# A change to a kernel

A Trainium2 kernel in Tile for eight cores. Each change is traced through the code before it is run; then its result is given, and at the end why.

## The inputs

From the reference program:

~~~python
kernel_name = 'mk_prb_d1_jaxref_r8_12c2d6'
~~~

The reference program's inputs, by name, type and shape, before any split over the cores:

~~~text
L0_attn_hidden_states: bfloat16 [4, 512, 512]
L0_attn_Wq: bfloat16 [4096, 512]
L0_attn_Wk: bfloat16 [1024, 512]
L0_attn_Wv: bfloat16 [1024, 512]
L0_attn_Wo: bfloat16 [512, 4096]
L0_attn_Wg: bfloat16 [4096, 512]
L0_attn_Win: bfloat16 [32, 512]
L0_attn_dt_bias: bfloat16 [32]
L0_attn_A_log_bias: bfloat16 [32]
L0_attn_gnorm_w: bfloat16 [128]
L0_ffn_router_w: bfloat16 [512, 16]
L0_ffn_router_b: bfloat16 [16]
L0_ffn_router_bias: bfloat16 [16]
L0_ffn_ew1: bfloat16 [16, 512, 128]
L0_ffn_eb1: bfloat16 [16, 128]
L0_ffn_ew2: bfloat16 [16, 512, 128]
L0_ffn_eb2: bfloat16 [16, 128]
L0_ffn_ew3: bfloat16 [16, 128, 512]
L0_ffn_eb3: bfloat16 [16, 512]
L0_ffn_sw1: bfloat16 [512, 256]
L0_ffn_sb1: bfloat16 [256]
L0_ffn_sw2: bfloat16 [512, 256]
L0_ffn_sb2: bfloat16 [256]
L0_ffn_sw3: bfloat16 [256, 512]
L0_ffn_sb3: bfloat16 [512]
~~~

## The kernel

This version passes the check below.

~~~python
import ml_dtypes
import numpy as np
import concourse.bass as bass
from concourse import mybir
from concourse.libnrt import PhysicalAddress
from concourse.replica_groups import get_dma_mask_from_physical, logical_to_physical_core_id
BF = mybir.dt.bfloat16
F32 = mybir.dt.float32
I32 = mybir.dt.int32
ALU = mybir.AluOpType
ACT = mybir.ActivationFunctionType
AX = mybir.AxisListType
GROUP = [list(range(8))]
def input_shard_spec():
    seq = ("core_a", "core_b")
    a = "L0_attn_"
    f = "L0_ffn_"
    return {
        a + "hidden_states": (seq, None, None),
        a + "Wq": ("hbm", None),
        a + "Wk": ("hbm", None),
        a + "Wv": ("hbm", None),
        a + "Wg": ("hbm", None),
        a + "Win": ("hbm", None),
        a + "dt_bias": ("hbm",),
        a + "A_log_bias": ("hbm",),
        a + "Wo": (None, "hbm"),
        f + "ew1": ("hbm", None, None),
        f + "ew2": ("hbm", None, None),
        f + "ew3": ("hbm", None, None),
        f + "eb1": ("hbm", None),
        f + "eb2": ("hbm", None),
        f + "eb3": ("hbm", None),
        f + "sw1": (None, "hbm"),
        f + "sw2": (None, "hbm"),
        f + "sb1": ("hbm",),
        f + "sb2": ("hbm",),
        f + "sw3": ("hbm", None),
    }
def _tables():
    inv = 1.0 / 10000.0 ** (np.arange(0, 128, 2, dtype=np.float32) / 128)
    ang = np.arange(512, dtype=np.float32)[None, :] * inv[:, None]
    cos = np.concatenate([np.cos(ang), np.cos(ang)], 0)
    sin = np.concatenate([np.sin(ang), -np.sin(ang)], 0)
    ident = np.eye(128, dtype=np.float32)
    ones = np.ones((128, 128), np.float32)
    mask = np.where(np.arange(128)[None, :] >= np.arange(128)[:, None], 0.0, -1e30).astype(np.float32)
    hot = np.zeros((128, 16, 16), np.float32)
    for h in range(16):
        hot[:, h, h] = 1.0 / 128
    sel = np.zeros((128, 16, 128), np.float32)
    for h in range(16):
        for r in (0, 32, 64):
            sel[r + h, h, :] = 1.0
    idt = np.concatenate([ident, np.arange(128, dtype=np.float32)[:, None], np.tile(np.arange(8, 0, -1, dtype=np.float32), (128, 1))], 1)
    spread = np.zeros((128, 128), np.float32)
    for h in range(16):
        spread[h, h::16] = 1.0
    step = np.zeros((128, 4, 128), np.float32)
    spare = [r for r in range(128) if r >= 96 or r % 32 >= 16]
    for b, r in enumerate(spare):
        if b < 68:
            sel[r, :, b + 1:] = 1.0
            step[r, :, b] = -1e30
    for r in range(116, 128):
        step[r, (r - 116) % 4, :] = 1.0
    ca = np.concatenate([ident, ones, mask, hot.reshape(128, -1), spread], 1)
    cb = np.concatenate([cos, sin], 1)
    return [t.astype(ml_dtypes.bfloat16) for t in (ca, cb, np.concatenate([sel.reshape(128, -1), step.reshape(128, -1)], 1))] + [idt]
def kernel(tc, ins, outs):
    nc = tc.nc
    out = outs[0]
    I = {k.replace("L0_attn_", "").replace("L0_ffn_", ""): v for k, v in ins.items()}
    ca_np, cb_np, sel_np, id_np = _tables()
    ca_d = nc.inline_tensor(ca_np, name="ca_tab")
    cb_d = nc.inline_tensor(cb_np, name="cb_tab")
    sel_d = nc.inline_tensor(sel_np, name="sel_tab")
    id_d = nc.inline_tensor(id_np, name="id_tab")
    pid = nc.sync.partition_id()
    half = pid % 2
    NOSYNC = mybir.DependencyInfo(mybir.DependencyClass.NoSync, mybir.DependencyReason.DATA)
    sp_last = [None]
    def sp(ins_):
        if sp_last[0] is not None:
            tc.add_manual_dep(ins_.ins, sp_last[0].ins.name, NOSYNC, reason="sp order")
        sp_last[0] = ins_
        return ins_
    phase = {"ln": [], "silu": [], "ln2": []}
    def act(ph, *a, **k):
        ins_ = nc.scalar.activation(*a, **k)
        if ph == "silu":
            prev = phase["ln"] if not phase["silu"] else phase["silu"][:1]
        elif ph == "ln2":
            prev = phase["silu"] if not phase["ln2"] else phase["ln2"][:1]
        else:
            prev = phase["ln"][:1]
        for p in prev:
            tc.add_manual_dep(ins_.ins, p.ins.name, NOSYNC, reason="act table order")
        phase[ph].append(ins_)
        return ins_
    with (
        tc.tile_pool(name="const", bufs=1) as cp,
        tc.tile_pool(name="ov", bufs=1) as ov,
        tc.tile_pool(name="work", bufs=2) as wp,
        tc.tile_pool(name="psmm", bufs=3, space=bass.MemoryType.PSUM) as pmm,
        tc.tile_pool(name="pssc", bufs=2, space=bass.MemoryType.PSUM) as psc,
        tc.tile_pool(name="psy", bufs=2, space=bass.MemoryType.PSUM) as psy,
        tc.tile_pool(name="pso", bufs=1, space=bass.MemoryType.PSUM) as pso,
    ):
        def mm_tile(dt=F32, shape=(128, 512)):
            return pmm.tile(list(shape), dt, tag="mm", name="mm")
        x = cp.tile([128, 4, 512], BF, name="x")
        xv = I["hidden_states"][0].rearrange("(t p) d -> p t d", p=128)
        nc.scalar.dma_start(out=x[:, 1], in_=xv[:, 1])
        for t in (0, 2, 3):
            sp(nc.sync.dma_start(out=x[:, t], in_=xv[:, t]))
        identt = cp.tile([128, 128], BF, name="identt")
        nc.scalar.dma_start(out=identt[:], in_=ca_d[:, 0:128])
        ld0 = nc.scalar.preload_act_table_set("natural_log_exp_and_others")
        phase["ln"].append(ld0)
        ident = identt[:]
        onef = cp.tile([128, 1], F32, name="onef")
        nc.vector.memset(onef[:], 1.0)
        eps = cp.tile([128, 1], F32, name="eps")
        nc.vector.memset(eps[:], 1e-5)
        warm = cp.tile([128, 512], BF, name="warm")
        nc.vector.memset(warm[:], 0.0)
        wps = pso.tile([128, 512], F32, tag="o", name="wps")
        for i in range(9):
            nc.tensor.matmul(wps[:], warm[:, 0:128], warm[:], start=True, stop=True)
        ca = cp.tile([128, 640], BF, name="ca")
        ones, mask = (ca[:, 128 * i:128 * i + 128] for i in range(2))
        spread = ca[0:16, 512:640]
        hot = ca[:, 256:512].rearrange("p (h m) -> p h m", h=16)
        WinT = cp.tile([128, 4, 16], BF, name="WinT")
        WkT = ov.tile([128, 4, 512], BF, name="WkT", offset=40960)
        sp(nc.sync.dma_start_transpose(out=WkT[:], in_=I["Wk"][:, :]))
        sp(nc.sync.dma_start_transpose(out=WinT[:], in_=I["Win"][:, :]))
        dtb = cp.tile([16, 2], BF, name="dtb")
        nc.gpsimd.dma_start(out=dtb[:, 0:1], in_=I["dt_bias"][:].unsqueeze(1))
        nc.gpsimd.dma_start(out=dtb[:, 1:2], in_=I["A_log_bias"][:].unsqueeze(1))
        cb = cp.tile([128, 1024], BF, name="cb")
        cosT, sinS = cb[:, 0:512], cb[:, 512:1024]
        idf = cp.tile([128, 137], F32, name="idf")
        nc.gpsimd.dma_start(out=idf[:], in_=id_d[:, :])
        one8 = cp.tile([1, 8], F32, name="one8")
        nc.vector.memset(one8[:], 1.0)
        rw = cp.tile([128, 4, 16], BF, name="rw")
        nc.gpsimd.dma_start(out=rw[:], in_=I["router_w"][:, :].rearrange("(k p) e -> p k e", p=128))
        rb = cp.tile([128, 2, 16], BF, name="rb")
        nc.gpsimd.dma_start(out=rb[:, 0, :], in_=I["router_b"][:].partition_broadcast(128))
        nc.gpsimd.dma_start(out=rb[:, 1, :], in_=I["router_bias"][:].partition_broadcast(128))
        nc.gpsimd.dma_start(out=ca[:], in_=ca_d[:, 128:768])
        nc.gpsimd.dma_start(out=cb[:], in_=cb_d[:, :])
        xT = ov.tile([128, 4, 512], BF, name="xT", offset=36864)
        sp(nc.sync.dma_start_transpose(out=xT[:], in_=I["hidden_states"][0]))
        WvT = ov.tile([128, 4, 512], BF, name="WvT", offset=45056)
        sp(nc.sync.dma_start_transpose(out=WvT[:], in_=I["Wv"][:, :]))
        WqT = []
        WgT = []
        WoT = []
        def load_t(lst, name, g, pool, src, **k):
            t = pool.tile([128, 4, 512], BF, name=f"{name}{g}", **k)
            sp(nc.sync.dma_start_transpose(out=t[:], in_=src))
            lst.append(t)
        for g in range(2):
            load_t(WqT, "WqT", g, ov, I["Wq"][g * 512:(g + 1) * 512, :], offset=g * 4096)
        w1 = ov.tile([128, 9, 4, 128], BF, name="w1", offset=61440)
        w2 = ov.tile([128, 9, 4, 128], BF, name="w2", offset=70656)
        w3 = cp.tile([128, 8, 512], BF, name="w3")
        w3c = cp.tile([128, 512], BF, name="w3c")
        spl = []
        def late_loads(spl):
            spl[0]()
            load_t(WqT, "WqT", 2, ov, I["Wq"][1024:1536, :], offset=8192)
            spl[1]()
            load_t(WqT, "WqT", 3, ov, I["Wq"][1536:2048, :], offset=12288)
            for t, s in ((w1, "sw1"), (w2, "sw2")):
                sp(nc.sync.dma_start(out=t[:, 8], in_=I[s][:, :].rearrange("(k p) i -> p k i", p=128)))
            sp(nc.sync.dma_start(out=w3c[:], in_=I["sw3"][:, :]))
        G3 = cp.tile([128, 512], BF, name="G3")
        nc.gpsimd.dma_start(out=G3[:], in_=sel_d[:, 2048:2560])
        sel = cp.tile([128, 2048], BF, name="sel")
        nc.gpsimd.dma_start(out=sel[0:116, :], in_=sel_d[0:116, 0:2048])
        sel3 = sel[:].rearrange("p (h j) -> p h j", h=16)
        brow = cp.tile([3, 128], BF, name="brow")
        nc.gpsimd.dma_start(out=brow[0:1, :], in_=I["sb1"][:].unsqueeze(0))
        nc.gpsimd.dma_start(out=brow[1:2, :], in_=I["sb2"][:].unsqueeze(0))
        nc.gpsimd.dma_start(out=brow[2:3, :], in_=I["gnorm_w"][:].unsqueeze(0))
        eb1r = cp.tile([8, 128], BF, name="eb1r")
        nc.gpsimd.dma_start(out=eb1r[:], in_=I["eb1"][:, :])
        eb2r = cp.tile([8, 128], BF, name="eb2r")
        nc.gpsimd.dma_start(out=eb2r[:], in_=I["eb2"][:, :])
        eb3a = cp.tile([9, 512], BF, name="eb3a")
        nc.gpsimd.dma_start(out=eb3a[0:8, :], in_=I["eb3"][:, :])
        nc.gpsimd.dma_start(out=eb3a[8:9, :], in_=I["sb3"][:].unsqueeze(0))
        onerow = cp.tile([128, 128], F32, name="onerow")
        nc.vector.memset(onerow[:], 1.0)
        gl = cp.tile([9, 512], BF, name="gl")
        nc.vector.memset(gl[:], 0.5)
        st = cp.tile([128, 4, 6], F32, name="st")
        mv = cp.tile([128, 4, 2], F32, name="mv")
        rs = cp.tile([128, 4], F32, name="rs")
        nm = cp.tile([128, 4], F32, name="nm")
        xn = ov.tile([128, 4, 512], BF, name="xn", offset=32768)
        xnT = cp.tile([128, 4, 512], BF, name="xnT")
        tail = []
        def dummies(n):
            for _ in range(n):
                nc.tensor.matmul(wps[:], warm[:, 0:128], warm[:], start=True, stop=True)
        order = []
        pe = []
        tp = {}
        def chain(i, to=order):
            if to:
                tc.add_manual_dep(i.ins, to[-1].ins.name, NOSYNC, reason="start order")
            to.append(i)
            return i
        def stats(t):
            chain(nc.vector.bn_stats(out=st[:, t], in_=x[:, t]))
        def aggr(t):
            chain(nc.vector.bn_aggr(out=mv[:, t], in_=st[:, t]))
            chain(act("ln", rs[:, t:t + 1], mv[:, t, 1:2], ACT.Ln, bias=eps[:, 0:1]), tail)
            chain(act("ln", rs[:, t:t + 1], rs[:, t:t + 1], ACT.Exp, scale=-0.5), tail)
        def normed(t, n):
            last = chain(nc.vector.tensor_scalar(out=xn[:, t], in0=x[:, t], scalar1=mv[:, t, 0:1], scalar2=rs[:, t:t + 1], op0=ALU.subtract, op1=ALU.mult))
            tp[t] = mm_tile(BF, (128, 4, 128)) if t < 3 else psy.tile([128, 4, 128], BF, tag="y", name="tp3")
            for k in range(4):
                chain(nc.tensor.transpose(tp[t][:, k], xn[:, t, k * 128:(k + 1) * 128], ident), pe)
            for _ in range(n):
                chain(nc.tensor.matmul(wps[:], warm[:, 0:128], warm[:], start=True, stop=True), pe)
            return last
        def evac(t):
            if t == 2:
                chain(nc.vector.tensor_copy(out=xnT[:, :, t * 128:(t + 1) * 128], in_=tp[t][:]))
            else:
                chain(nc.scalar.activation(xnT[:, :, t * 128:(t + 1) * 128], tp[t][:], ACT.Copy), tail)
        stats(0)
        stats(1)
        aggr(0)
        aggr(1)
        stats(2)
        normed(0, 1)
        aggr(2)
        stats(3)
        normed(1, 2)
        aggr(3)
        evac(0)
        evac(1)
        normed(2, 2)
        lastcp = normed(3, 2)
        evac(2)
        evac(3)
        def proj(ps, lhs, rhs):
            for k in range(4):
                mm = nc.tensor.matmul(ps, lhs(k), rhs(k), start=(k == 0), stop=(k == 3))
            return mm
        def after(ins_, prev):
            tc.add_manual_dep(ins_.ins, prev.ins.name, NOSYNC, reason="start order")
            return ins_
        Win2 = cp.tile([128, 4, 2, 16], BF, name="Win2")
        after(nc.vector.tensor_copy(out=Win2[:], in_=WinT[:].unsqueeze(2).to_broadcast([128, 4, 2, 16])), lastcp)
        dbp = psy.tile([128, 2], F32, tag="y", name="dbp")
        nc.tensor.matmul(dbp[:], spread, dtb[:], start=True, stop=True)
        dtbf = cp.tile([128, 2], F32, name="dtbf")
        after(nc.vector.tensor_copy(out=dtbf[:], in_=dbp[:]), lastcp)
        zp = psy.tile([128, 128], F32, tag="y", name="zp")
        for c in range(4):
            proj(zp[32 * c:32 * c + 32, :], lambda k: Win2[:, k].rearrange("p a h -> p (a h)"), lambda k: xnT[:, k, c * 128:(c + 1) * 128])
        def dtile(name, i):
            return ov.tile([128, 128], F32, name=name, offset=49152 + 512 * i)
        nA = cp.tile([128, 1], F32, name="nA")
        after(act("ln", nA[:], dtbf[:, 1:2], ACT.Exp), tail[-1])
        z = dtile("z", 0)
        nc.vector.tensor_scalar(out=z[:], in0=zp[:], scalar1=dtbf[:, 0:1], scalar2=None, op0=ALU.add)
        za = dtile("za", 1)
        nc.vector.scalar_tensor_tensor(out=za[:], in0=z[:], scalar=-1.0, in1=z[:], op0=ALU.mult, op1=ALU.min)
        act("ln", za[:], za[:], ACT.Exp)
        act("ln", za[:], za[:], ACT.Ln, bias=1.0)
        dt = dtile("dt", 2)
        nc.vector.scalar_tensor_tensor(out=dt[:], in0=z[:], scalar=0.0, in1=za[:], op0=ALU.max, op1=ALU.add)
        gg = dtile("gg", 3)
        nc.vector.tensor_scalar(out=gg[:], in0=dt[:], scalar1=nA[:, 0:1], scalar2=-1.0, op0=ALU.mult, op1=ALU.mult)
        G = dtile("G", 4)
        nc.vector.tensor_tensor_scan(out=G[:], data0=onerow[:], data1=gg[:], initial=0.0, op0=ALU.mult, op1=ALU.add)
        ld = dtile("ld", 5)
        nc.vector.tensor_scalar(out=ld[:], in0=dt[:], scalar1=1e-30, scalar2=None, op0=ALU.max)
        act("ln", ld[:], ld[:], ACT.Ln)
        nc.vector.tensor_tensor(out=ld[:], in0=ld[:], in1=G[:], op=ALU.subtract)
        lp = ov.tile([128, 3, 128], BF, name="lp", offset=49152 + 512 * 10)
        lres = ld
        for part_ in range(3):
            nc.vector.tensor_copy(out=lp[:, part_], in_=lres[:])
            if part_ < 2:
                lr = dtile(f"lres{part_}", 12 + part_)
                nc.vector.tensor_tensor(out=lr[:], in0=lres[:], in1=lp[:, part_], op=ALU.subtract)
                lres = lr
        res = G
        for part_ in range(3):
            gh = ov.tile([128, 128], BF, name=f"gh{part_}", offset=49152 + 512 * 6 + 256 * part_)
            nc.vector.tensor_copy(out=gh[:], in_=res[:])
            for c in range(4):
                nc.vector.tensor_copy(out=G3[32 * part_:32 * part_ + 16, c * 128:(c + 1) * 128], in_=gh[32 * c:32 * c + 16, :])
            if part_ < 2:
                nres = dtile(f"res{part_}", 8 + part_)
                nc.vector.tensor_tensor(out=nres[:], in0=res[:], in1=gh[:], op=ALU.subtract)
                res = nres
        eg16 = cp.tile([128, 128], BF, name="eg16")
        act("ln", eg16[:], G[:], ACT.Exp)
        ldd = nc.dram_tensor("ld_dram", [3, 4, 32, 128], BF)
        spl.append(lambda: sp(nc.sync.dma_start(out=ldd[:, :, :, :].rearrange("l c h j -> (c h) l j"), in_=lp[:])))
        spl.append(lambda: sp(nc.sync.dma_start(out=sel3[116:128, :, :], in_=ldd[:, :, :, :].rearrange("l c h j -> (l c) h j")[:, 0:16, :])))
        late_loads(spl)
        egd = nc.dram_tensor("eg_dram", [4, 32, 128], BF)
        sp(nc.sync.dma_start(out=egd[:, :, :].rearrange("c h i -> (c h) i"), in_=eg16[:]))
        eG = ov.tile([128, 3, 16, 128], BF, name="eG", offset=32768)
        def tied(ins_, prev):
            return after(ins_, prev) if ins_.ins.engine == mybir.EngineType.DVE else ins_
        def rope(ps, dst, adder, mul=nc.vector):
            nc.scalar.activation(dst, ps[:], ACT.Copy)
            t1 = wp.tile([128, 512], BF, name="t1", tag="t1", bufs=3)
            tied(mul.tensor_tensor(out=t1[:], in0=dst, in1=cosT, op=ALU.mult), router_end)
            t2 = wp.tile([128, 512], BF, name="t2", tag="t2", bufs=3)
            tied(mul.tensor_tensor(out=t2[0:64], in0=dst[64:128], in1=sinS[64:128], op=ALU.mult), router_end)
            tied(mul.tensor_tensor(out=t2[64:128], in0=dst[0:64], in1=sinS[0:64], op=ALU.mult), router_end)
            adder.tensor_tensor(out=dst, in0=t1[:], in1=t2[:], op=ALU.add)
        kT = cp.tile([128, 4, 512], BF, name="kT")
        ktok = cp.tile([128, 4, 3, 128], BF, name="ktok")
        vt = cp.tile([128, 4, 512], BF, name="vt")
        kps = [mm_tile() for _ in range(3)] + [psc.tile([128, 512], F32, tag="sc", name="kp")]
        for hf in range(2):
            fs = slice(hf * 256, hf * 256 + 256)
            for g in range(4):
                proj(kps[g][:, fs], lambda k: WkT[:, k, g * 128:(g + 1) * 128], lambda k: xnT[:, k, fs])
        lg = psy.tile([128, 4, 16], F32, tag="y", name="lg")
        for t in range(4):
            proj(lg[:, t], lambda k: xT[:, k, t * 128:(t + 1) * 128], lambda k: rw[:, k, :])
        csp = psy.tile([128, 16], F32, tag="y", name="csp")
        proj(csp[:], lambda k: ones, lambda k: rw[:, k, :])
        cs = cp.tile([128, 16], F32, name="cs")
        nc.vector.tensor_copy(out=cs[:], in_=csp[:])
        L = cp.tile([128, 4, 16], F32, name="L")
        rbf = cp.tile([128, 2, 16], F32, name="rbf")
        nc.vector.tensor_scalar(out=nm[:], in0=mv[:, :, 0], scalar1=-1.0, scalar2=None, op0=ALU.mult)
        nc.vector.tensor_copy(out=rbf[:], in_=rb[:])
        for t in range(4):
            nc.vector.scalar_tensor_tensor(out=L[:, t], in0=cs[:], scalar=nm[:, t:t + 1], in1=lg[:, t], op0=ALU.mult, op1=ALU.add)
            nc.vector.scalar_tensor_tensor(out=L[:, t], in0=L[:, t], scalar=rs[:, t:t + 1], in1=rbf[:, 0], op0=ALU.mult, op1=ALU.add)
        r4 = cp.tile([128, 4], F32, name="r4")
        nc.vector.tensor_reduce(out=r4[:], in_=L[:], axis=AX.X, op=ALU.max)
        bc4 = lambda t: t.unsqueeze(2).to_broadcast([128, 4, 16])
        nc.vector.tensor_tensor(out=L[:], in0=L[:], in1=bc4(r4[:]), op=ALU.subtract)
        act("ln", L[:], L[:], ACT.Exp)
        nc.vector.tensor_reduce(out=r4[:], in_=L[:], axis=AX.X, op=ALU.add)
        nc.vector.reciprocal(out=r4[:], in_=r4[:])
        S = cp.tile([128, 4, 16], F32, name="S")
        nc.vector.tensor_tensor(out=S[:], in0=L[:], in1=bc4(r4[:]), op=ALU.mult)
        nc.vector.tensor_tensor(out=S[:], in0=S[:], in1=rbf[:, 1].unsqueeze(1).to_broadcast([128, 4, 16]), op=ALU.add)
        gm = cp.tile([128, 4, 4], F32, name="gm")
        nc.vector.tensor_reduce(out=gm[:], in_=S[:].rearrange("p t (g e) -> p (t g) e", g=4), axis=AX.X, op=ALU.max)
        mx = cp.tile([128, 4, 2], F32, name="mx")
        mn = cp.tile([128, 4, 2], F32, name="mn")
        nc.vector.tensor_tensor(out=mx[:], in0=gm[:, :, 0:2], in1=gm[:, :, 2:4], op=ALU.max)
        nc.vector.tensor_tensor(out=mn[:], in0=gm[:, :, 0:2], in1=gm[:, :, 2:4], op=ALU.min)
        th = cp.tile([128, 4, 2], F32, name="th")
        nc.vector.tensor_tensor(out=th[:, :, 0], in0=mx[:, :, 0], in1=mx[:, :, 1], op=ALU.min)
        nc.vector.tensor_tensor(out=th[:, :, 1], in0=mn[:, :, 0], in1=mn[:, :, 1], op=ALU.max)
        nc.vector.tensor_tensor(out=th[:, :, 0], in0=th[:, :, 0], in1=th[:, :, 1], op=ALU.max)
        kp = cp.tile([128, 4, 4], F32, name="kp")
        nc.vector.tensor_tensor(out=kp[:], in0=gm[:], in1=th[:, :, 0:1].to_broadcast([128, 4, 4]), op=ALU.is_lt)
        nc.vector.tensor_scalar(out=kp[:], in0=kp[:], scalar1=-1e30, scalar2=None, op0=ALU.mult)
        Sm = cp.tile([128, 4, 16], F32, name="Sm")
        nc.vector.tensor_tensor(out=Sm[:].rearrange("p t (g e) -> p (t g) e", g=4), in0=S[:].rearrange("p t (g e) -> p (t g) e", g=4),
                                in1=kp[:].rearrange("p t g -> p (t g)").unsqueeze(2).to_broadcast([128, 16, 4]), op=ALU.add)
        m8 = cp.tile([128, 4, 8], F32, name="m8")
        for t in range(4):
            nc.vector.max(out=m8[:, t], in_=Sm[:, t])
        nc.vector.tensor_tensor(out=Sm[:], in0=Sm[:], in1=m8[:, :, 1:2].to_broadcast([128, 4, 16]), op=ALU.is_ge)
        nc.vector.tensor_tensor(out=S[:], in0=S[:], in1=Sm[:], op=ALU.mult)
        gp = psy.tile([16, 512], F32, tag="y", name="gp")
        for t in range(4):
            nc.tensor.transpose(gp[:, t * 128:(t + 1) * 128], S[:, t], idf[:, 0:128])
        gT = cp.tile([16, 512], BF, name="gT")
        act("ln", gT[:], gp[:], ACT.Copy)
        cnp = psy.tile([1, 64], F32, tag="y", name="cnp")
        nc.tensor.matmul(cnp[:], onef[:], Sm[:].rearrange("p t e -> p (t e)"), start=True, stop=True)
        gd = nc.dram_tensor("gate_dram", [16, 512], BF)
        for g in range(2):
            load_t(WgT, "WgT", g, ov, I["Wg"][g * 512:(g + 1) * 512, :], offset=16384 + g * 4096)
        sp(nc.sync.dma_start(out=eG[:], in_=egd[1:4, 0:16, :].partition_broadcast(128)))
        sp(nc.sync.dma_start(out=gd[:, :], in_=gT[:]))
        key = cp.tile([1, 8], F32, name="key")
        kf = cp.tile([1, 8], F32, name="kf")
        ki = cp.tile([1, 16], I32, name="ki")
        idx = cp.tile([1, 8], F32, name="idx")
        dhalf = nc.vector.partition_id() % 2
        nc.vector.tensor_reduce(out=kf[:], in_=cnp[:].rearrange("p (t e) -> p e t", t=4)[:, bass.ds(dhalf * 8, 8), :], axis=AX.X, op=ALU.add)
        nc.vector.tensor_scalar(out=kf[:], in0=kf[:], scalar1=0.5, scalar2=8.0, op0=ALU.is_gt, op1=ALU.mult)
        nc.vector.tensor_tensor(out=kf[:], in0=kf[:], in1=idf[0:1, 129:137], op=ALU.add)
        nc.vector.max(out=key[:], in_=kf[:])
        nc.vector.tensor_scalar(out=kf[:], in0=key[:], scalar1=-1.0, scalar2=16.0, op0=ALU.mult, op1=ALU.add)
        nc.vector.tensor_scalar(out=idx[:], in0=kf[:], scalar1=7.5, scalar2=-8.0, op0=ALU.is_gt, op1=ALU.mult)
        nc.vector.tensor_tensor(out=idx[:], in0=idx[:], in1=kf[:], op=ALU.add)
        nc.vector.tensor_copy(out=ki[:, 8:16], in_=idx[:])
        router_end = nc.vector.tensor_copy(out=ki[:, 0:8], in_=key[:])
        _, which = nc.values_load_multi_w_load_instructions(
            ki[0:1, 8:16], engines=(mybir.EngineType.SP,), min_val=0, max_val=7,
            skip_runtime_bounds_check_because="a permutation of 0..7")
        gb = ov.tile([128, 8, 512], BF, name="gb", offset=45056)
        def load_slot(e):
            i = which[e]
            sp(nc.sync.dma_start(out=w1[:, e], in_=I["ew1"][bass.ds(i, 1), :, :].rearrange("e (k p) i -> p (e k) i", p=128)))
            sp(nc.sync.dma_start(out=w2[:, e], in_=I["ew2"][bass.ds(i, 1), :, :].rearrange("e (k p) i -> p (e k) i", p=128)))
            sp(nc.sync.dma_start(out=gb[:, e], in_=gd[bass.ds(half * 8 + i, 1), :].rearrange("e t -> (e t)").partition_broadcast(128)))
            sp(nc.sync.dma_start(out=w3[:, e], in_=I["ew3"][bass.ds(i, 1), :, :].rearrange("e i d -> i (e d)")))
        for e in range(4):
            load_slot(e)
            if e == 1:
                sp(nc.sync.dma_start(out=gl[0:8, :], in_=gd[bass.ds(half * 8, 8), :]))
        for g in range(2, 4):
            load_t(WgT, "WgT", g, ov, I["Wg"][g * 512:(g + 1) * 512, :], offset=16384 + g * 4096)
        for e in range(4, 8):
            load_slot(e)
        for g in range(4):
            load_t(WoT, "WoT", g, cp, I["Wo"][:, g * 512:(g + 1) * 512])
        for g in range(4):
            rope(kps[g], kT[:, g, :], nc.gpsimd, nc.gpsimd if g < 1 else nc.vector)
        for t in range(4):
            ps = mm_tile()
            proj(ps[:], lambda k: xnT[:, k, t * 128:(t + 1) * 128], lambda k: WvT[:, k, :])
            nc.scalar.activation(vt[:, t], ps[:], ACT.Copy)
        Pd = cp.tile([128, 4, 16, 128], BF, name="Pd")
        q = cp.tile([128, 16, 512], BF, name="q")
        def q_head(h):
            g = h // 4
            ps = mm_tile() if h < 14 else psy.tile([128, 512], F32, tag="y", name="ps")
            proj(ps[:], lambda k: WqT[g][:, k, (h % 4) * 128:(h % 4 + 1) * 128], lambda k: xnT[:, k, :])
            rope(ps, q[:, h, :], nc.vector if h % 4 == 3 else nc.gpsimd)
        def decay(h):
            gbp = psc.tile([128, 512], F32, tag="sc", name="gbp")
            nc.tensor.matmul(gbp[:], sel3[:, h, :], G3[:], start=True, stop=False)
            nc.tensor.matmul(gbp[:].rearrange("p (c i) -> p c i", c=4)[:, :, 68:128], ident, mask[:, 68:128].unsqueeze(1).to_broadcast([128, 4, 60]), start=False, stop=True)
            act("ln", Pd[:, :, h, :], gbp[:].rearrange("p (c i) -> p c i", c=4), ACT.Exp)
        bp = psy.tile([128, 3], BF, tag="y", name="bp")
        nc.tensor.transpose(bp[:], brow[:], ident[0:3, 0:3])
        bc = cp.tile([128, 18], F32, name="bc")
        gnw = cp.tile([128, 1], F32, name="gnw")
        nc.vector.tensor_copy(out=bc[:, 16:18], in_=bp[:, 0:2])
        nc.vector.tensor_copy(out=gnw[:], in_=bp[:, 2:3])
        gnc = gnw[:, 0:1]
        pick = cp.tile([8, 8], BF, name="pick")
        def pick_slots():
            ip = psy.tile([8, 8], F32, tag="y", name="ip")
            nc.tensor.matmul(ip[:], one8[:], idx[:], start=True, stop=True)
            nc.vector.tensor_scalar(out=pick[:], in0=ip[:], scalar1=idf[0:8, 128:129], scalar2=None, op0=ALU.is_equal)
        def bias_slots():
            bsp = psy.tile([128, 2, 8], F32, tag="y", name="bsp")
            for i, b in enumerate((eb1r, eb2r)):
                nc.tensor.matmul(bsp[:, i], b[:], pick[:], start=True, stop=True)
            nc.vector.tensor_copy(out=bc[:, 0:16], in_=bsp[:].rearrange("p a e -> p (a e)"))
        def hidden(e, act_, u, fill=lambda: None):
            b1c, b2c = (e, 8 + e) if e < 8 else (16, 17)
            p1 = mm_tile()
            proj(p1[:], lambda k: w1[:, e, k, :], lambda k: xnT[:, k, :])
            fill()
            s1 = wp.tile([128, 512], BF, name="s1", tag="s1")
            for hf in range(2):
                fs = slice(hf * 256, hf * 256 + 256)
                act_(s1[:, fs], p1[:, fs], ACT.Silu, bias=bc[:, b1c:b1c + 1])
                if e < 8:
                    nc.vector.tensor_tensor(out=s1[:, fs], in0=s1[:, fs], in1=gb[:, e, fs], op=ALU.mult)
                p2 = mm_tile(F32, (128, 256))
                proj(p2[:], lambda k: w2[:, e, k, :], lambda k: xnT[:, k, fs])
                nc.vector.scalar_tensor_tensor(out=u[:, fs], in0=p2[:], scalar=bc[:, b2c:b2c + 1], in1=s1[:, fs], op0=ALU.add, op1=ALU.mult)
        def down():
            for c in range(4):
                nc.tensor.matmul(acc[c][:], u8[:, c * 128:(c + 1) * 128], w3c[:], start=False, stop=False)
        def shared_hidden():
            ld1 = nc.scalar.preload_act_table_set("silu_and_others")
            for p in phase["ln"]:
                tc.add_manual_dep(ld1.ins, p.ins.name, NOSYNC, reason="act table order")
            phase["silu"].append(ld1)
            hidden(8, lambda *a, **k: act("silu", *a, **k), u8)
        u8 = cp.tile([128, 512], BF, name="u8")
        dnext = 0
        for h in range(16):
            want = min(16, max(0, ((h - 2) * 4) // 3 + 1))
            while dnext < want:
                decay(dnext)
                dnext += 1
            q_head(h)
            if h == 5:
                pick_slots()
            if h == 13:
                bias_slots()
                shared_hidden()
                ET = mybir.EngineType
                _, used = nc.values_load_multi_w_load_instructions(
                    ki[0:1, 0:8], engines=(ET.PE, ET.Activation, ET.DVE), min_val=1, max_val=16,
                    skip_runtime_bounds_check_because="a key of 1..16")
            if h >= 8 and h % 2 == 0:
                g = h // 2 - 4
                tp = mm_tile(BF, (128, 3, 128))
                for c in range(3):
                    nc.tensor.transpose(tp[:, c], kT[:, g, c * 128:(c + 1) * 128], ident)
                nc.scalar.activation(ktok[:, g], tp[:], ACT.Copy)
        sg = ov.tile([128, 16, 512], BF, name="sg", offset=0)
        yg = sg
        def gate(h):
            ps = mm_tile()
            mm = proj(ps[:], lambda k: WgT[h // 4][:, k, (h % 4) * 128:(h % 4 + 1) * 128], lambda k: xnT[:, k, :])
            act("silu", sg[:, h, :], ps[:], ACT.Silu)
            return mm
        acc = [psc.tile([128, 512], F32, tag="sc", name="acc"), psc.tile([128, 512], F32, tag="sc", name="acc"),
               psy.tile([128, 512], F32, tag="y", name="acc"), psy.tile([128, 512], F32, tag="y", name="acc")]
        for c in range(4):
            nc.tensor.matmul(acc[c][:], gl[:, c * 128:(c + 1) * 128], eb3a[:], start=True, stop=False)
        def slots(e):
            with tc.If(used[e] > 8):
                hidden(e, nc.scalar.activation, u8, down)
                nc.vector.tensor_copy(out=w3c[:], in_=w3[:, e, :])
                if e < 7:
                    slots(e + 1)
        slots(0)
        gate(0)
        gend = gate(1)
        for c in range(4):
            fin = nc.tensor.matmul(acc[c][:], u8[:, c * 128:(c + 1) * 128], w3c[:], start=False, stop=True)
            after(fin, gend)
        base = [ov.tile([128, 512], F32, name=f"base{c}", offset=45056 + 2048 * c) for c in range(4)]
        for c in range(4):
            nc.vector.scalar_tensor_tensor(out=base[c][:], in0=x[:, c], scalar=0.5, in1=acc[c][:], op0=ALU.mult, op1=ALU.add)
        St = ov.tile([128, 4, 2, 512], BF, name="St", offset=53248)
        def attn(g, c, late=False):
            cl = slice(c * 128, (c + 1) * 128)
            hs = slice(4 * g, 4 * g + 4)
            sc = psc.tile([128, 4, 128], F32, tag="sc", name="sc")
            nc.tensor.matmul(sc[:], kT[:, g, cl], q[:, hs, cl], start=True, stop=True)
            Pm = wp.tile([128, 4, 128], BF, name="Pm", tag="Pm")
            nc.vector.tensor_tensor(out=Pm[:], in0=sc[:], in1=Pd[:, c, hs, :], op=ALU.mult)
            if c < 3:
                xw = wp.tile([128, 4, 128], BF, name="xw", tag="xw")
                nc.gpsimd.tensor_tensor(out=xw[:], in0=vt[:, c, g * 128:(g + 1) * 128].unsqueeze(1).to_broadcast([128, 4, 128]),
                                        in1=Pd[:, c, hs, 127:128].to_broadcast([128, 4, 128]), op=ALU.mult)
                cps = mm_tile()
                nc.tensor.matmul(cps[:], ktok[:, g, c, :], xw[:].rearrange("p h e -> p (h e)"), start=True, stop=True)
                new, old = St[:, g, c % 2], St[:, g, (c + 1) % 2]
                if c == 0:
                    nc.scalar.activation(new, cps[:], ACT.Copy)
                else:
                    sd = wp.tile([128, 4, 128], BF, name="sd", tag="sd")
                    nc.gpsimd.tensor_tensor(out=sd[:], in0=old.rearrange("p (h e) -> p h e", h=4),
                                            in1=eG[:, c - 1, hs, 127:128].to_broadcast([128, 4, 128]), op=ALU.mult)
                    nc.vector.tensor_tensor(out=new, in0=cps[:], in1=sd[:].rearrange("p h e -> p (h e)"), op=ALU.add)
            yp = psy.tile([128, 4, 128], F32, tag="y", name="yp")
            nc.tensor.matmul(yp[:], vt[:, c, g * 128:(g + 1) * 128], Pm[:], start=True, stop=(c == 0))
            if c > 0:
                old = St[:, g, (c + 1) % 2]
                qd = wp.tile([128, 4, 128], BF, name="qd", tag="qd")
                nc.vector.tensor_tensor(out=qd[:], in0=q[:, hs, cl], in1=eG[:, c - 1, hs, :], op=ALU.mult)
                for j in range(4):
                    nc.tensor.matmul(yp[:, j], old[:, j * 128:(j + 1) * 128], qd[:, j, :], start=False, stop=(j == 3))
            nc.scalar.activation(q[:, hs, cl], yp[:], ACT.Square)
            if late:
                nc.vector.scalar_tensor_tensor(out=sg[:, hs, cl], in0=yp[:], scalar=gnc, in1=sg[:, hs, cl], op0=ALU.mult, op1=ALU.mult)
                return
            ysb = wp.tile([128, 4, 128], BF, name="ysb", tag="ysb")
            nc.scalar.activation(ysb[:], yp[:], ACT.Copy, scale=gnc)
            nc.vector.tensor_tensor(out=sg[:, hs, cl], in0=ysb[:], in1=sg[:, hs, cl], op=ALU.mult)
        every = [ov.tile([128, 8, 512], BF, name=f"every{c}", offset=(16384, 24576, 61440, 69632)[c]) for c in range(4)]
        part = [cp.tile([128, 512], BF, name=f"part{c}") for c in range(4)]
        def scale(c, g0=0, g1=4):
            cl = slice(c * 128, (c + 1) * 128)
            for g in range(g0, g1):
                hs = slice(4 * g, 4 * g + 4)
                if True:
                    ss = mm_tile(F32, (128, 4, 128))
                    nc.tensor.matmul(ss[:], ones, q[:, hs, cl], start=True, stop=True)
                    lnw = wp.tile([128, 4, 128], F32, name="lnw", tag="lnw")
                    act("ln2", lnw[:], ss[:], ACT.Ln, bias=eps[:, 0:1], scale=1.0 / 128)
                    rsw = wp.tile([128, 4, 128], BF, name="rsw", tag="rsw")
                    act("ln2", rsw[:], lnw[:], ACT.Exp, scale=-0.5)
                    nc.vector.tensor_tensor(out=yg[:, hs, cl], in0=rsw[:], in1=sg[:, hs, cl], op=ALU.mult)
        ops = {}
        def project(c, lo, hi, h0=0, h1=16):
            cl = slice(c * 128, (c + 1) * 128)
            if h0 == 0:
                ops[c, lo] = psc.tile([128, 512], F32, tag="sc", name="op") if c == 3 else pso.tile([128, 512], F32, tag="o", name="op")
            op = ops[c, lo]
            for h in range(h0, h1):
                nc.tensor.matmul(op[:, 0:hi - lo], yg[:, h, cl], WoT[h // 4][:, h % 4, lo:hi], start=(h == 0), stop=(h == 15))
            if h1 == 16:
                return nc.vector.tensor_tensor(out=part[c][:, lo:hi], in0=op[:, 0:hi - lo], in1=base[c][:, lo:hi], op=ALU.add)
        def exchange(c, lo, hi, sem):
            cl = slice(c * 128, (c + 1) * 128)
            ev = every[c][:].rearrange("p r f -> p (r f)")[:, 8 * lo:8 * hi].rearrange("p (r f) -> p r f", r=8)
            for arm in tc.SwitchCoreId([mybir.EngineType.Pool], n=128):
                me = arm.logical
                r = me % 8
                phys = [logical_to_physical_core_id(me - r + t) for t in (r, 0)]
                dst = PhysicalAddress.from_phys(phys[1])
                cc.remote_dma(ev[:, r, :], part[c][:, lo:hi], remote_sem=sem, pid=dst.pnc, routing_id=dst.rid,
                              dma_engine_mask=get_dma_mask_from_physical(*phys))
                if r == 0:
                    total = sum(
                        get_dma_mask_from_physical(logical_to_physical_core_id(me + t), phys[0]).bit_count() for t in range(8))
                    cc.wait_inc(sem, total, acquire=[ev])
        def recv(c, lo, hi, prev):
            cl = slice(c * 128, (c + 1) * 128)
            ev = every[c][:].rearrange("p r f -> p (r f)")[:, 8 * lo:8 * hi].rearrange("p (r f) -> p r f", r=8)
            e2 = ev.rearrange("p (s t) f -> p s t f", t=2)
            add = nc.vector.tensor_tensor(out=e2[:, :, 0], in0=e2[:, :, 0], in1=e2[:, :, 1], op=ALU.add)
            if prev is not None:
                after(add, prev)
            nc.sync.dma_start(out=out[:, cl, lo:hi].rearrange("s p d -> p s d"), in_=e2[:, :, 0])
        z_d = nc.inline_tensor(np.zeros((1, 4096), ml_dtypes.bfloat16), name="z_tab")
        def run(plan):
            for step in plan.split():
                if step[0] == "g":
                    gate(int(step[1:]))
                elif step[0] == "A":
                    attn(int(step[1]), int(step[2]), True)
                elif step[0] == "a":
                    attn(int(step[1]), int(step[2]))
                else:
                    scale(int(step[1]), int(step[2]), int(step[3]))
        run("g2 g3 a00 g4 a01 g5 g6 g7 a10 g8 a11 g9 a02 g10 g11 a20 g12 a12 g13 a21 a03 g14 a22 g15")
        for c in (2, 3, 0, 1):
            sp(nc.sync.dma_start(out=every[c][:].rearrange("p r f -> p (r f)"), in_=z_d[0, :].partition_broadcast(128)))
        ld2 = nc.scalar.preload_act_table_set("natural_log_exp_and_others")
        for p in phase["silu"]:
            tc.add_manual_dep(ld2.ins, p.ins.name, NOSYNC, reason="act table order")
        phase["ln2"].append(ld2)
        run("A30 s001 A31 s012 A13 s023 A32 s034")
        project(0, 0, 512, 0, 12)
        run("s101 A23 s112")
        project(0, 0, 512, 12, 16)
        with tc.collective(replica_groups=GROUP, shared_outs=[t[:] for t in every], sems=5) as cc:
            exchange(0, 0, 512, cc.sems[0])
            run("A33 s123 s134")
            p1 = project(1, 0, 512)
            run("s202 s224")
            exchange(1, 0, 512, cc.sems[1])
            recv(0, 0, 512, p1)
            run("s302")
            p2 = project(2, 0, 512)
            exchange(2, 0, 512, cc.sems[2])
            run("s324")
            recv(1, 0, 512, p2)
            p3 = project(3, 0, 256)
            exchange(3, 0, 256, cc.sems[3])
            p4 = project(3, 256, 512)
            exchange(3, 256, 512, cc.sems[4])
            recv(2, 0, 512, p3)
            recv(3, 0, 256, p4)
            recv(3, 256, 512, None)
~~~

## The check

Each version is built for the chip and then run in the instruction-level simulator with its race detector on. The run must end, and the outputs must be finite and agree with the reference within bounds. A version can fail by a data race, a semaphore race, a deadlock, NaN or inf, wrong values, a read of memory that it has not written, or a refusal by the build. The simulator fills memory that was never written with NaN and refuses most reads of bytes that still belong to an earlier tile. Tile gives a tile its slot at its first write; tiles of one tag take their slots in the order in which the code first writes them, while other ready work may be reordered; a deadlock over slots is found when the kernel is built. The race detector takes semaphore waits and drains, with what follows from them, as order. Queue order serves between TensorE's matmuls and transposes, except in the row-tile case below; on another engine it does not order a compute instruction's write after an earlier compute instruction's read, whatever the distance. It also counts as data races, when nothing orders them, two engines on one PSUM bank and 32-partition quadrant, reads included; two matmuls from different row tiles of one tiling mode into one bank and quadrant; and two Pool instructions in which different Q7 cores both read or both write the same 16 partitions, the cores being counted from each operand's start partition. A wait on an engine's compute instruction covers its earlier compute instructions. Most reads of SBUF or PSUM bytes last written under another tensor's name are refused, padding included.

## Change 1, to the kernel above

~~~diff
--- before.py
+++ after.py
@@ -624,16 +624,16 @@
                     attn(int(step[1]), int(step[2]))
                 else:
                     scale(int(step[1]), int(step[2]), int(step[3]))
-        run("g2 g3 a00 g4 a01 g5 g6 g7 a10 g8 a11 g9 a02 g10 g11 a20 g12 a12 g13 a21 a03 g14 a22 g15")
+        run("g2 g3 a00 g4 a01 g5 a02 g6 a03 g7 a10 g8 a11 g9 a12 g10 a20 g11 a21 g12 a13 g13 a22 g14 a23 g15")
         for c in (2, 3, 0, 1):
             sp(nc.sync.dma_start(out=every[c][:].rearrange("p r f -> p (r f)"), in_=z_d[0, :].partition_broadcast(128)))
         ld2 = nc.scalar.preload_act_table_set("natural_log_exp_and_others")
         for p in phase["silu"]:
             tc.add_manual_dep(ld2.ins, p.ins.name, NOSYNC, reason="act table order")
         phase["ln2"].append(ld2)
-        run("A30 s001 A31 s012 A13 s023 A32 s034")
+        run("A30 s001 A31 s012 s023 A32 s034")
         project(0, 0, 512, 0, 12)
-        run("s101 A23 s112")
+        run("s101 s112")
         project(0, 0, 512, 12, 16)
         with tc.collective(replica_groups=GROUP, shared_outs=[t[:] for t in every], sems=5) as cc:
             exchange(0, 0, 512, cc.sems[0])
~~~

### Trace

1. The diff, in order.
   - Hunk a, first plan string: a02 and a03 move ahead of a10, and a12, a13, a20, a21, a22 move relative to the gates. a13 and a23 now take the non-late path. It touches `sg`, `q`, `St`, and tags sc, y, mm, Pm, xw, sd, qd, ysb.
   - Hunk b: `A13` leaves the plan after `ld2`.
   - Hunk c: `A23` leaves the plan between `s101` and `s112`.

2. Coverage of attn calls. The new first plan holds a00 a01 a02 a03, a10 a11 a12 a13, a20 a21 a22 a23. The later plans hold A30, A31, A32 and, inside the collective, A33. That is 16 pairs, each once. Gates: 0 and 1 run before the plan and g2 to g15 in it, so 16 heads, each once. Nothing is lost or doubled.

3. State order. `new, old = St[:, g, c % 2], St[:, g, (c + 1) % 2]`. For g=0, c=0 writes slot 0, c=1 reads 0 and writes 1, c=2 reads 1 and writes 0, c=3 reads slot 0. Each group still runs c=0,1,2,3 in program order: a20, a21, a22, a23 for g=2 and a10, a11, a12, a13 for g=1. The recurrence reads written halves, and reuse of slot 0 at c=2 follows c=1's reads in traced order.

4. Do a13 and a23 on the other path use anything illegal? They now run `nc.scalar.activation(ysb[:], yp[:], ACT.Copy, scale=gnc)` and then a Vector multiply of `ysb` with `sg` in SBUF. One input is PSUM on ScalarE, none on Pool, and `ysb` is written before it is read. The algebra is the late form with one bf16 rounding. ScalarE's Copy is in every table set by the Trainium skill's page "ScalarE: Activation LUTs", so the earlier place before `ld2` needs no other table.

5. Scale calls. `scale(c, g0, g1)` reads `q[:, hs, cl]` squares and `sg[:, hs, cl]`. s012 needs a10, s023 needs a20, s034 needs A30; s101, s112 need a01, a11; s324 needs a23 and A33. All precede. The removed A13 and A23 took no wait with them: s302 still follows a13.

6. Gates against attention: which heads does each attn read of `sg`? `hs = slice(4 * g, 4 * g + 4)`, and the last line is `nc.vector.tensor_tensor(out=sg[:, hs, cl], in0=ysb[:], in1=sg[:, hs, cl], op=ALU.mult)`. Its operand must already hold gates 4g to 4g+3, each from `act("silu", sg[:, h, :], ps[:], ACT.Silu)`.
   - g=0: heads 0 to 3; gates 0, 1, g2, g3 come before a00. Covered.
   - g=1: heads 4 to 7; g4, g5, g6, g7 come before a10. Covered.
   - g=2: heads 8 to 11; the string reads "g8 a11 g9 a12 g10 a20 g11". At a20 only 8, 9 and 10 exist. Gate 11 is traced after it.
   - g=3: g12, g13, g14, g15 all precede A30. Covered.
   The old string had "g10 g11 a20", which supplied head 11.

7. Could reordering place gate 11 ahead of a20's multiply? Dependencies follow traced accesses: the multiply reads and writes `sg[:, 8:12, 0:128]`, and gate 11 writes `sg[:, 11, :]` afterwards, overlapping it. That makes a write after read and a write after write, so gate 11 is held behind the multiply, never pulled ahead.

8. What do the bytes hold? `sg` sits at offset 0, 1024 bytes per head, so head 11 columns 0:128 occupy 11264 to 11519 per partition. `WqT2` was loaded at `offset=8192` with 4096 bytes, 8192 to 12287. It wrote these bytes last. No line writes `sg` head 11 under the name `sg` before a20: `yg = sg` is only an alias, written by scale later. So the multiply reads bytes last written under another tensor's name, which is refused. They are finite bf16 weights, not untouched memory, so NaN is not the natural symptom.

9. Even if the read went through, gate 11 would then overwrite head 11 of chunk 0, discarding y for it; wrong values would follow only after the refused read.

10. Remaining places: pso, psc and psy tiles keep their bufs and first-write order per tag; the exchange, `wait_inc` and zero-fill lines are unchanged. No lock over slots shows up.

11. Weighing: the missing gate 11 at a20 is on every schedule and every core. It is met when the Vector multiply of a20 reads `sg` head 11, before the collective and before any output. The forecast is a refused read of another tile's bytes.

Verdict before the run: it reads memory that it has not written, or goes out of bounds (chance of passing: 3 in 100).

### Result

The version read memory that it had not written, or went out of bounds.

~~~text
concourse.bass_interp.WorkerFailure: Worker process crashed during simulation: 1 (exit code 1), 2 (exit code 1), 3 (exit code 1), 4 (exit code 1), 5 (exit code 1), 6 (exit code 1), 7 (exit code 1), 8 (exit code 1)
Worker 1 raised RuntimeError: Attempt to read data for sbuf tensor sg_917 (id: 139) accessed memory that's potentially conflicting with
- WqT2_323 (line 163, id: 60)
(The other workers' errors are in this exception's `raised`, and on stderr.)
~~~

## Trying a fix

Step 6 found this fault and step 8 its addresses. The message's `sg_917` is the tile `sg`, read at head 11 by the multiply of a20; `WqT2_323` is the `WqT2` tile that still owns those bytes. Gate 11 has to be traced before a20.

~~~diff
--- before.py
+++ after.py
@@ -625,5 +625,5 @@
                 else:
                     scale(int(step[1]), int(step[2]), int(step[3]))
-        run("g2 g3 a00 g4 a01 g5 a02 g6 a03 g7 a10 g8 a11 g9 a12 g10 a20 g11 a21 g12 a13 g13 a22 g14 a23 g15")
+        run("g2 g3 a00 g4 a01 g5 a02 g6 a03 g7 a10 g8 a11 g9 a12 g10 g11 a20 a21 g12 a13 g13 a22 g14 a23 g15")
         for c in (2, 3, 0, 1):
             sp(nc.sync.dma_start(out=every[c][:].rearrange("p r f -> p (r f)"), in_=z_d[0, :].partition_broadcast(128)))
~~~

With g11 ahead of a20, gates 8 to 11 have written all of `sg[:, 8:12]` before group 2 reads it. Groups 0, 1 and 3 already follow their four gates. The 16 gates and 16 attention steps stay complete, and each group keeps its chunk order. a20 and a21 now stand side by side, using two slots each of `sc`, `y`, `Pm`, `xw` and `ysb`. A slot deadlock or a second hidden fault is possible but unlikely, since every tile of these tags still has its readers traced before reuse. Chance of passing: 92 in 100.

The patched version passed the check.

By the code all four gates of group 2 now precede its first read of `sg`, and the passing run bears out that this was the fault; the patched version was not run on a chip. The patch cures the fault. It gives up only gate 11's place between a20 and a21, which then stand side by side, and keeps every other part of the change. The code shows no other place to mend.

## Why change 1 failed

The deciding rule is the check's own: most reads of bytes last written under another tensor's name are refused, and this Vector multiply's is one of them. The message names no instruction, but by the code the reader is the last multiply of `attn(2, 0)`, since every other read of `sg` in the range of `WqT2` is traced after all four of its gates. Before the change, the plan's "g10 g11 a20" protected that line.

A chip would be harmed too (not run). By the code, head 11 of chunk 0 would be multiplied by query weights. The later-traced gate 11, ordered after that multiply by the overlap, would then overwrite the product with a bare gate value, losing the attention result.

The trace in hindsight. The forecast was right. Step 6 decided it by listing gates against heads, and step 8 gave the conflicting tile with correct bytes. One step is false. Step 10 says "pso, psc and psy tiles keep their bufs and first-write order per tag". For psc and psy the order does change: the third attention tile of tags sc and y in the plan was a10's and is now a02's; only pso is unaffected. This did not touch the verdict. The patched version keeps that altered order of sc and y tiles exactly, since only gate 11, whose tile has tag mm, moves against the attention steps. Its passing run therefore settles the question of slots for that order, and it also keeps a13 and a23 on the `ysb` path that step 4 accepted.

To carry over. When a plan string that interleaves producers and grouped consumers is reordered, list for each consumer every slice it reads (here four gates per `attn` group) and confirm that all their producers are traced before it, especially where the tile overlays an older one.
